# A change to a kernel

A Trainium2 kernel in raw Bass. Each change is traced through the code before it is run; then its result is given, and at the end why.

## The inputs

From the reference program:

~~~python
kernel_name = 'mk_recurrent_d1_jaxref_r4_cca3bb'
_drawn_inputs = setup_inputs
def setup_inputs(seed: int=0):
    np.random.seed(seed)
    _w = jnp.asarray
    def _L0_attn_setup():
        import jax, jax.numpy as jnp
        import numpy as np
        BATCH, SEQ, D_MODEL, N_HEADS, D_HEAD = (2, 512, 512, 16, 128)
        ATTN_SCALE = np.sqrt(D_HEAD).astype(np.float32)
        IGNORE = jnp.float32(-100000.0)
        key = jax.random.key(seed)
        ks = jax.random.split(key, 5)
        init = 1.0 / np.sqrt(D_MODEL)
        return {'x': jax.random.normal(ks[0], (BATCH, SEQ, D_MODEL), jnp.float32), 'W_Q': jax.random.normal(ks[1], (N_HEADS, D_MODEL, D_HEAD), jnp.float32) * init, 'W_K': jax.random.normal(ks[2], (N_HEADS, D_MODEL, D_HEAD), jnp.float32) * init, 'W_V': jax.random.normal(ks[3], (N_HEADS, D_MODEL, D_HEAD), jnp.float32) * init, 'W_O': jax.random.normal(ks[4], (N_HEADS, D_HEAD, D_MODEL), jnp.float32) * init, 'b_Q': jnp.zeros((N_HEADS, D_HEAD), jnp.float32), 'b_K': jnp.zeros((N_HEADS, D_HEAD), jnp.float32), 'b_V': jnp.zeros((N_HEADS, D_HEAD), jnp.float32), 'b_O': jnp.zeros((D_MODEL,), jnp.float32)}
    _L0_attn_in = _L0_attn_setup()
    def _L0_ffn_setup():
        import jax, jax.numpy as jnp
        import numpy as np
        HIDDEN = 512
        INTER = 1408
        B, S = (2, 512)
        def _ternary(key, shape):
            return jax.random.randint(key, shape, -1, 2).astype(jnp.float32)
        key = jax.random.key(seed)
        ks = jax.random.split(key, 7)
        x = jax.random.normal(ks[0], (B, S, HIDDEN), dtype=jnp.float32)
        gate_w = _ternary(ks[1], (INTER, HIDDEN))
        up_w = _ternary(ks[2], (INTER, HIDDEN))
        down_w = _ternary(ks[3], (HIDDEN, INTER))
        gate_s = jax.random.uniform(ks[4], (INTER,), minval=0.01, maxval=0.1, dtype=jnp.float32)
        up_s = jax.random.uniform(ks[5], (INTER,), minval=0.01, maxval=0.1, dtype=jnp.float32)
        down_s = jax.random.uniform(ks[6], (HIDDEN,), minval=0.01, maxval=0.1, dtype=jnp.float32)
        return {'x': x, 'gate_w': gate_w, 'up_w': up_w, 'down_w': down_w, 'gate_s': gate_s, 'up_s': up_s, 'down_s': down_s}
    _L0_ffn_in = _L0_ffn_setup()
    _d = {'L0_attn_x': _L0_attn_in['x'], 'L0_attn_W_Q': _L0_attn_in['W_Q'], 'L0_attn_W_K': _L0_attn_in['W_K'], 'L0_attn_W_V': _L0_attn_in['W_V'], 'L0_attn_W_O': _L0_attn_in['W_O'], 'L0_attn_b_Q': _L0_attn_in['b_Q'], 'L0_attn_b_K': _L0_attn_in['b_K'], 'L0_attn_b_V': _L0_attn_in['b_V'], 'L0_attn_b_O': _L0_attn_in['b_O'], 'L0_ffn_gate_w': _L0_ffn_in['gate_w'], 'L0_ffn_up_w': _L0_ffn_in['up_w'], 'L0_ffn_down_w': _L0_ffn_in['down_w'], 'L0_ffn_gate_s': _L0_ffn_in['gate_s'], 'L0_ffn_up_s': _L0_ffn_in['up_s'], 'L0_ffn_down_s': _L0_ffn_in['down_s']}
    _x0 = _d['L0_attn_x']
    _d['L0_attn_x'] = jax.random.normal(jax.random.fold_in(jax.random.key(seed), 1), (4, 512, 512), dtype=_x0.dtype)
    del _x0
    return _d
def setup_inputs(seed=0):
    import zlib
    import numpy as np
    out = dict(_drawn_inputs(seed))
    spreads = {'L0_attn_b_Q': (0.0, 0.315),
     'L0_attn_b_K': (0.0, 0.8),
     'L0_attn_b_V': (0.0, 0.1),
     'L0_attn_b_O': (0.0, 0.1)}
    factors = {}
    for name, (base, spread) in spreads.items():
        noise = np.random.default_rng([zlib.crc32(name.encode()), seed]).standard_normal(out[name].shape)
        drawn = base * np.exp(spread * noise) if base else spread * noise
        out[name] = jnp.asarray(drawn.astype(out[name].dtype))
    for name, factor in factors.items():
        out[name] = (out[name] * factor).astype(out[name].dtype)
    return out
~~~

## The kernel

This version passes the check below. Parts that the changes do not touch are left out, as marked.

~~~python
from contextlib import ExitStack
import concourse.bass as bass
from concourse import mybir
ALU = mybir.AluOpType
ACT = mybir.ActivationFunctionType
AX_X = mybir.AxisListType.X
F32 = mybir.dt.float32
F16 = mybir.dt.float16
ds = bass.ds
P = 128
B, S, D = 4, 512, 512
T = B * S
H, E = 16, 128
F = 1408
KT = D // P
TT = S // P
MT = F // P
# ... lines 18 to 23 stand in the diff
SCORE_SCALE = float(E) ** -0.5 / WS ** 2
MASKED = -1.0e5 / SCORE_SCALE
EPS = 1e-5
# ... lines 27 to 44 stand in the diff
    out_tiles = out.rearrange("(t p) d -> t p d", p=P)
    parked = nc.dram_tensor("parked_silu", (T, D), F32, kind="Internal").ap()
    parked_chunks = parked.rearrange("(c t p) d -> c p t d", t=TT, p=P)
    parked_tiles = parked.rearrange("(t p) d -> t p d", p=P)
    with ExitStack() as ctx:
        def sb(name, shape, dt):
            return ctx.enter_context(nc.sbuf_tensor(name, shape, dt))
        def sem(name):
            return ctx.enter_context(nc.semaphore(name))
        group = 2 * SLICES * 512
        arena = sb("arena", [P, 69632], F16)
        def carve(at, size, dt=F16):
            part = arena[:, at:at + size * (2 if dt == F32 else 1)]
            return (part.bitcast(F32) if dt == F32 else part), at + size * (2 if dt == F32 else 1)
        fw, at = carve(group, 2 * MT * 3 * 512)
        FW = [fw.rearrange("p (s m w n) -> p s m w n", s=2, m=MT, w=3)[:, part] for part in (0, 1)]
        x_in, at = carve(at, TT * D, F32)
        ffn_in, at = carve(at, 2 * 3 * 512, F32)
        silu_gate, at = carve(at, S, F32)
        hidden, at = carve(at, S, F32)
        ht, at = carve(at, 2 * 3 * S)
        ffn_out, at = carve(at, TT * D, F32)
        x_in = x_in.rearrange("p (t d) -> p t d", t=TT)
        ffn_in = ffn_in.rearrange("p (s w n) -> p s w n", s=2, w=3)
        HT = [ht.rearrange("p (a s n) -> p a s n", a=2, s=3)[:, part] for part in (0, 1)]
# ... lines 70 to 85 stand in the diff
        silu_again = silu_again.rearrange("p (s d) -> p s d", s=2)
        XT = [sb(f"XT_{n}", [P, KT, T], F16) for n in ("hi", "lo")]
        V = [sb(f"V_{n}", [P, 2, TT, HG * E], F16) for n in ("hi", "lo")]
        Q = [sb(f"Q_{n}", [P, S], F16) for n in ("hi", "lo")]
        K = [sb(f"K_{n}", [P, S], F16) for n in ("hi", "lo")]
        w_in = sb("w_in", [P, 2, 512], F32)
        ident = sb("ident", [P, P], F32)
        mask = sb("mask", [P, 2, P], F32)
        cols_in = sb("cols_in", [P, 3 * H + 2 * MT], F32)
        biases = sb("biases", [P, 3 * H], F32)
        ffn_scales = sb("ffn_scales", [P, 2 * MT], F32)
        b_o_rows = sb("b_o_rows", [P, D], F32)
        down_rows = sb("down_rows", [P, D], F32)
        ones = sb("ones", [P, 1], F32)
        lo_abs = sb("lo_abs", [P, 3 * 512], F16)
        lo_sums = sb("lo_sums", [P, MT], F32)
# ... lines 102 to 110 left out
        rstd = sb("rstd", [P, TT], F32)
        row_max = sb("row_max", [P, TT], F32)
        neg_max = sb("neg_max", [P, TT], F32)
        row_sum = sb("row_sum", [P, TT], F32)
# ... lines 115 to 123 stand in the diff
        const_scaled = sem("const_scaled")
        blank_ok = sem("blank_ok")
        ident_ok = sem("ident_ok")
        x_loaded = [sem(f"x_loaded{i}") for i in range(TT)]
# ... lines 128 to 148 left out
        down_mm = sem("down_mm")
        down_scaled = sem("down_scaled")
        down_silu = sem("down_silu")
        park_done = sem("park_done")
# ... lines 153 to 174 stand in the diff
        acc_ready = sem("acc_ready")
        tail_loaded = [sem("tail_loaded0"), sem("tail_loaded1")]
        last_loaded = sem("last_loaded")
        base_mul = sem("base_mul")
        base_ok = sem("base_ok")
        last_mm = sem("last_mm")
# ... lines 181 to 184 left out
        tail_add = sem("tail_add")
        stored = [sem("stored0"), sem("stored1")]
        def w_at(owner, part, sl, col=0, width=512):
            at = ((owner // SLICES) % 2) * group + (part * SLICES * 512 + sl * 512 + col)
            return W[:, ds(at, width)]
        def head_of(u):
            return (u // SLICES) * HG + u % HG
        def bias_of(kind, u):
            return biases[:, ds(head_of(u) + kind * H, 1)]
        block = ctx.enter_context(nc.Block())
        @block.sync
        def _(sp):
            def load_x(c):
                for t in range(TT):
                    sp.dma_start(x_in[:, t], x_tiles[TT * c + t]).then_inc(x_loaded[t], 16)
            load_x(0)
            for m in range(2):
                sp.dma_start(ffn_in[:, m], ffn_w[m]).then_inc(ffn_loaded[m], 16)
            sp.dma_start(cols_in[:], cols).then_inc(const_loaded, 16)
            sp.dma_start(down_rows[:], down_s.partition_broadcast(P)).then_inc(const_loaded, 16)
            sp.dma_start(b_o_rows[:], b_o.partition_broadcast(P)).then_inc(const_loaded, 16)
            sp.wait_ge(xt_mm, KT)
            load_x(1)
            with sp.Fori(1, MT // 2) as i:
                for par in range(2):
                    sp.wait_ge(fw_lo, 3 * (2 * i + par - 1))
                    sp.dma_start(ffn_in[:, par], ffn_w[2 * i + par]).then_inc(ffn_loaded[par], 16)
            sp.wait_ge(fw_lo, 3 * (MT - 2))
            sp.dma_start(ffn_in[:, 0], ffn_w[MT - 1]).then_inc(ffn_loaded[0], 16)
            for c in range(2, B):
# ... lines 215 to 246 stand in the diff
            nc.gpsimd.memset(ident[:], 0.0).then_inc(blank_ok, 1)
            nc.gpsimd.memset(mask[:], 0.0).then_inc(blank_ok, 1)
            nc.gpsimd.memset(ones[:], 1.0).then_inc(ident_ok, 1)
            pool.wait_ge(blank_ok, 2)
            nc.gpsimd.affine_select(out=ident[:], in_=ident[:], compare_op=ALU.not_equal, fill=1.0, base=0,
# ... lines 252 to 255 left out
            nc.gpsimd.tensor_scalar(ffn_scales[:], cols_in[:, 3 * H:], 1.0 / WS, None, ALU.mult).then_inc(const_scaled, 1)
            nc.gpsimd.tensor_scalar(biases[:], cols_in[:, 0:3 * H], WS, None, ALU.mult).then_inc(const_scaled, 1)
            nc.gpsimd.tensor_scalar(down_rows[:], down_rows[:], 1.0 / WS, None, ALU.mult).then_inc(const_scaled, 1)
            pool.wait_ge(score_mm, 1)
# ... lines 260 to 283 stand in the diff
                for n, k in enumerate(tiles):
                    for i, (a, b) in enumerate(passes):
                        mm = nc.tensor.matmul(out, stationary(a, k), moving(b, k),
                                              start=first and n == 0 and i == 0,
                                              stop=last and n == len(tiles) - 1 and i == len(passes) - 1)
                return mm
            def transpose_x(c, k):
                to = xt_bank(c, k)
                if k >= 2 and to is XB[k % 2]:
                    pe.wait_ge(xt_lo, KT * c + k - 1)
                for t in range(TT):
                    if k == 0:
                        pe.wait_ge(xn_ok, TT * c + t + 1)
                    tr = nc.tensor.transpose(to[:, t * P:(t + 1) * P], x_in[:, t, k * P:(k + 1) * P], ident[:])
                tr.then_inc(xt_mm, 1)
            def project_ffn(bank_, w, c, m, exact, tiles=range(KT), first=True, last=True):
# ... lines 300 to 302 left out
            def down(c, m, slot, tiles, start, stop, exact):
                for t in tiles:
                    if start and not (isinstance(c, int) and c == 0):
                        pe.wait_ge(down_scaled, TT * (c - 1) + t + 1)
                    mm = product(DOWN[t][:], lambda a, _: HT[a][:, slot, t * P:(t + 1) * P],
                                 lambda b, _: FW[b][:, m, 2, :], [0], start, stop,
                                 EXACT_MOVING if exact else PASSES)
                    if stop:
                        mm.then_inc(down_mm, 1)
            def step(c, m, slot, before, exact, split_weights=False):
# ... lines 313 to 316 left out
                if isinstance(m, int) and m == 0:
                    pe.wait_ge(xt_lo, KT * (c + 1))
# ... lines 319 to 329 left out
            def end_chunk(c, exact):
                for k in range(2, KT):
                    transpose_x(c + 1, k)
                step(c, MT - 1, 2, (c, MT - 2, 1), exact)
                step(c + 1, 0, 0, (c, MT - 1, 2), exact)
            def later_chunks(exact):
                step(0, 9, 1, (0, 8, 0), exact)
                end_chunk(0, exact)
                with pe.Fori(1, B - 1) as c:
                    step(c, 1, 1, (c, 0, 0), exact)
# ... lines 340 to 342 left out
                    steps(c, 6, 10, exact)
                    end_chunk(c, exact)
                step(B - 1, 1, 1, (B - 1, 0, 0), exact)
# ... lines 346 to 359 stand in the diff
                transpose_x(0, k)
            pe.wait_ge(fw_lo, 1)
            for k in range(KT):
                pe.wait_ge(xt_lo, k + 1)
                mm = project_ffn(GATE, 0, 0, 0, False, [k], k == 0, k == KT - 1)
            mm.then_inc(gate_mm, 1)
            pe.wait_ge(fw_lo, 2)
            project_ffn(UP, 1, 0, 0, False).then_inc(up_mm, 1)
            step(0, 1, 1, (0, 0, 0), False, True)
# ... lines 369 to 372 left out
            pe.wait_ge(lo_summed, MT)
            pe.wait_ge(xt_lo, KT + 1)
            nc.tensor.matmul(XB[0][0:1, 0:MT], ones[:], lo_sums[:], start=True, stop=True).then_inc(lo_mm, 1)
            step(0, 8, 0, (0, 7, 1), False, True)
            def project_head(bank_, sl, n, signal):
# ... lines 378 to 386 stand in the diff
                    mm = product(SC[b_][:, col:col + width], lambda a, _: Q[a][:, i * P:(i + 1) * P],
# ... lines 388 to 431 stand in the diff
                later_chunks(True)
                pe.wait_ge(w_lo, SLICES)
                attention_begins(True)
            with pe.Else():
# ... lines 436 to 470 stand in the diff
                act.wait_ge(ffn_loaded[par], 16 * (m // 2 + 1))
                for w in range(3):
                    nc.scalar.activation(FW[0][:, m, w, :], ffn_in[:, par, w], ACT.Copy, scale=WS).then_inc(fw_hi, 1)
                if not (isinstance(m, int) and m == 0):
                    sum_lo(m - 1)
            def sum_lo(m):
                act.wait_ge(fw_lo, 3 * m + 3)
                if not (isinstance(m, int) and m == 0):
                    act.wait_ge(lo_summed, m)
                nc.scalar.activation(lo_abs[:], FW[1][:, m].rearrange("p w n -> p (w n)"), ACT.Abs,
                                     accum_out=lo_sums[:, ds(m, 1)]).then_inc(lo_summed, 1)
            def split_attn(sl):
                act.wait_ge(w_loaded, 16 * (sl + 1))
                nc.scalar.activation(w_at(sl, 0, sl % SLICES), w_in[:, sl % 2], ACT.Copy, scale=WS).then_inc(w_hi, 1)
# ... lines 485 to 487 left out
            def split_x(c, k):
                act.wait_ge(xt_mm, KT * c + k + 1)
                nc.scalar.activation(XT[0][:, k, ds(c * S, S)], xt_bank(c, k)[:], ACT.Copy).then_inc(xt_hi, 1)
            def silu_down(c, tiles):
                for t in tiles:
                    act.wait_ge(down_scaled, TT * c + t + 1)
                    nc.scalar.activation(ffn_out[:, t], ffn_out[:, t], ACT.Silu).then_inc(down_silu, 1)
            def park(c):
                act.wait_ge(down_silu, TT * (c + 1))
                act.dma_start(parked_chunks[c], ffn_out).then_inc(park_done, 16)
            def step(c, m, slot, down_of=None):
                n = MT * c + m
                act.wait_ge(gate_mm, n + 1)
                nc.scalar.activation(silu_gate, GATE[:], ACT.Silu, scale=ffn_scales[:, ds(m, 1)]).then_inc(gate_silu, 1)
# ... lines 502 to 504 left out
                nc.scalar.activation(HT[0][:, slot], hidden, ACT.Copy).then_inc(ht_hi, 1)
# ... lines 506 to 538 left out
            sum_lo(MT - 1)
            step(0, 8, 0)
            step(0, 9, 1)
            end_chunk(0)
            for c in range(1, B):
                step(c, 1, 1)
                if c < B - 1:
                    root(c + 1)
                    steps(c, 2, 6)
                    split_x(c + 1, 0)
                    split_x(c + 1, 1)
                    steps(c, 6, 10)
# ... lines 551 to 562 stand in the diff
                    width = (i + 1) * P
                    e = nc.scalar.activation(probs[:, at:at + width], SC[b_][:, col:col + width], ACT.Exp,
# ... lines 565 to 607 stand in the diff
            def split_ffn(m, par, parts=range(3)):
                for w in parts:
                    dve.wait_ge(fw_hi, 3 * m + w + 1)
                    nc.vector.scalar_tensor_tensor(out=FW[1][:, m, w, :], in0=ffn_in[:, par, w], scalar=WS,
                                                   in1=FW[0][:, m, w, :], op0=ALU.mult,
                                                   op1=ALU.subtract).then_inc(fw_lo, 1)
            def split_attn(sl):
                dve.wait_ge(w_hi, sl + 1)
                nc.vector.scalar_tensor_tensor(out=w_at(sl, 1, sl % SLICES), in0=w_in[:, sl % 2], scalar=WS,
                                               in1=w_at(sl, 0, sl % SLICES), op0=ALU.mult,
                                               op1=ALU.subtract).then_inc(w_lo, 1)
            def normalise(c):
# ... lines 620 to 626 left out
                nc.vector.tensor_scalar(var_eps[:], moments[:, :, 1], EPS, None, ALU.add).then_inc(var_ok, 1)
# ... lines 628 to 630 left out
                nc.vector.tensor_tensor(newton_a[:], rstd0[:], rstd0[:], ALU.mult).then_inc(rstd_step, 1)
                dve.wait_ge(rstd_step, 4 * c + 2)
                nc.vector.scalar_tensor_tensor(out=newton_b[:], in0=newton_a[:], scalar=-0.5, in1=var_eps[:],
                                               op0=ALU.mult, op1=ALU.mult).then_inc(rstd_step, 1)
                dve.wait_ge(rstd_step, 4 * c + 3)
                nc.vector.scalar_tensor_tensor(out=rstd[:], in0=newton_b[:], scalar=1.5, in1=rstd0[:],
                                               op0=ALU.add, op1=ALU.mult).then_inc(rstd_step, 1)
                dve.wait_ge(rstd_step, 4 * c + 4)
                for t in range(TT):
                    nc.vector.tensor_scalar(x_in[:, t], x_in[:, t], moments[:, t, 0:1], rstd[:, t:t + 1],
                                            ALU.subtract, ALU.mult).then_inc(xn_ok, 1)
            def split_x(c, k):
                dve.wait_ge(xt_hi, KT * c + k + 1)
                nc.vector.tensor_tensor(XT[1][:, k, ds(c * S, S)], xt_bank(c, k)[:], XT[0][:, k, ds(c * S, S)],
                                        ALU.subtract).then_inc(xt_lo, 1)
            def scale_down(c, tiles):
                for t in tiles:
                    dve.wait_ge(down_mm, TT * c + t + 1)
                    if t == 0 and not (isinstance(c, int) and c == 0):
                        dve.wait_ge(park_done, 16 * c)
                    nc.vector.tensor_tensor(ffn_out[:, t], DOWN[t][:], down_rows[:], ALU.mult).then_inc(down_scaled, 1)
            def step(c, m, slot, down_of=None):
# ... lines 653 to 660 left out
                nc.vector.tensor_tensor(HT[1][:, slot], hidden, HT[0][:, slot], ALU.subtract).then_inc(ht_lo, 1)
# ... lines 662 to 695 left out
            nc.vector.tensor_reduce(lo_total[:], XB[0][0:1, 0:MT], AX_X, ALU.add).then_inc(lo_known, 1)
            dve.wait_ge(lo_known, 1)
            nc.vector.tensor_scalar(exact_flag[:], lo_total[:], 0.0, None, ALU.is_equal).then_inc(lo_known, 1)
            step(0, 8, 0)
            step(0, 9, 1)
            end_chunk(0)
            for c in range(1, B):
                step(c, 1, 1)
                if c < B - 1:
                    normalise(c + 1)
                    steps(c, 2, 6)
                    split_x(c + 1, 0)
                    split_x(c + 1, 1)
                    steps(c, 6, 10)
# ... lines 710 to 724 stand in the diff
                    nc.vector.tensor_tensor(SC[b_][:, col:col + blocks * P], SC[b_][:, col:col + blocks * P],
                                            mask[:, 0:blocks, :].rearrange("p b k -> p (b k)"),
                                            ALU.add).then_inc(masked, 1)
                dve.wait_ge(masked, 3 * n + 3)
                for i, b_, col, _ in SCORE_TILES:
                    r = nc.vector.reduce_max(row_max[:, i:i + 1], SC[b_][:, col:col + (i + 1) * P], AX_X)
# ... lines 731 to 797 stand in the diff
                    dve.wait_ge(base_ok, TT)
                dve.wait_ge(last_mm, t + 1)
                nc.vector.scalar_tensor_tensor(out=silu_last[:, t], in0=LAST[t][:], scalar=WS ** -2,
                                               in1=silu_last[:, t], op0=ALU.mult, op1=ALU.mult).then_inc(last_mul, 1)
                dve.wait_ge(last_mul, t + 1)
                nc.vector.tensor_tensor(silu_last[:, t], silu_last[:, t], acc[:, TAIL + t],
                                        ALU.add).then_inc(last_sum, 1)
def kernel(L0_attn_x, L0_attn_W_Q, L0_attn_W_K, L0_attn_W_V, L0_attn_W_O, L0_attn_b_Q, L0_attn_b_K, L0_attn_b_V,
# ... lines 806 to 809 left out
    x = np.ascontiguousarray(L0_attn_x).reshape(T, D)
    def up_like(w):
        return np.asarray(w).reshape(MT, P, KT, P).transpose(0, 3, 2, 1).reshape(MT, P, 1, 512)
    down = np.asarray(L0_ffn_down_w).T.reshape(MT, P, 1, D)
# ... lines 814 to 817 left out
    attn_w = np.ascontiguousarray(np.concatenate(
# ... lines 819 to 830 left out
~~~

## The check

Each version is built for the chip and then run in the instruction-level simulator with its race detector on. The run must end, and the outputs must be finite and agree with the reference within bounds. A version can fail by a data race, a semaphore race, a deadlock, NaN or inf, wrong values, a read of memory that it has not written, or a refusal by the build. The simulator fills memory that was never written with NaN and refuses most reads of bytes that still belong to an earlier tile.

## Change 1, to the kernel above

~~~diff
--- before.py
+++ after.py
@@ -18,6 +18,7 @@
 HG = 4
 NU = B * H
 TAIL = T // P - TT
+TAIL_ADDED = (H // HG - 1) * (T // P)
 SLICES = 4 * KT
 V_SL, Q_SL, K_SL, O_SL = 0, KT, 2 * KT, 3 * KT
 WS = 16.0
@@ -27,18 +28,11 @@
 SCORE_TILES = [(3, 0, 0, 0), (2, 1, 0, 512), (0, 1, 384, 896), (1, 2, 0, 1024)]
 P_AT = {i: at for i, _, _, at in SCORE_TILES}
 DIAGONALS = [(0, 384, 1), (1, 256, 2), (2, 128, 1)]
-KEY_TILES = [(0, 0, 0, 0), (1, 1, 0, 512), (3, 1, 384, 896), (2, 2, 0, 1024)]
-BANK_SPANS = [(0, 512), (512, 512), (1024, 256)]
+PT_ROWS, PT_COLS = 2 * TT, TT
 PW = 1280
 PASSES = ((0, 0), (0, 1), (1, 0))
 EXACT_STATIONARY = ((0, 0), (0, 1))
 EXACT_MOVING = ((0, 0), (1, 0))
-def a0_before(u):
-    return 3 + 2 * u
-def a1_before(u, when):
-    return {"early": 3 + u, "middle": 2 * u - 1, "late": 59 + u}[when]
-def slot_of(m):
-    return m % 2 if m < MT - 1 else 2
 def build(nc, x, ffn_w, attn_w, cols, b_o, down_s, out):
     x_chunks = x.rearrange("(c t p) d -> c p t d", t=TT, p=P)
     x_tiles = x.rearrange("(t p) d -> t p d", p=P)
@@ -70,16 +64,18 @@
         ffn_out = ffn_out.rearrange("p (t d) -> p t d", t=TT)
         W, at = carve(0, 2 * group)
         z, at = carve(at, 2 * 2 * HG * S)
-        pt, at = carve(at, 2 * PW)
+        p_split, at = carve(at, 2 * PW)
+        pt, at = carve(at, PT_ROWS * PT_COLS * P)
         probs, at = carve(at, PW, F32)
         acc, at = carve(at, (T // P) * D, F32)
-        x_again, at = carve(at, 2 * D, F32)
-        silu_again, at = carve(at, 2 * D, F32)
         Z = [z.rearrange("p (s b h n) -> p s b h n", s=2, b=2, h=HG)[:, part] for part in (0, 1)]
-        PT = [pt.rearrange("p (s n) -> p s n", s=2)[:, part] for part in (0, 1)]
+        pt_rows = pt.rearrange("p (r n) -> p r n", r=PT_ROWS)
+        pt_blocks = pt.rearrange("p (b k) -> p b k", k=P)
         acc = acc.rearrange("p (t d) -> p t d", d=D)
         x_last, at = carve(0, TT * D, F32)
         silu_last, at = carve(at, TT * D, F32)
+        x_again, at = carve(at, 2 * D, F32)
+        silu_again, at = carve(at, 2 * D, F32)
         x_last = x_last.rearrange("p (t d) -> p t d", t=TT)
         silu_last = silu_last.rearrange("p (t d) -> p t d", t=TT)
         x_again = x_again.rearrange("p (s d) -> p s d", s=2)
@@ -115,9 +111,11 @@
         inv_sum = sb("inv_sum", [P, TT], F32)
         bank = [ctx.enter_context(nc.psum_tensor(f"bank{i}", [P, 512], F32)) for i in range(8)]
         GATE, UP, XB, DOWN = bank[0], bank[1], bank[2:4], bank[4:8]
-        A0, A1, SC, TR = bank[2], bank[3], [bank[0], bank[1], bank[4]], bank[5:8]
-        ZB = TR[0]
-        LAST = [A1, A0, SC[0], SC[1]]
+        QB, KB, VB, OB = bank[2], bank[3], bank[1], bank[7]
+        SC, ZB = [bank[0], bank[4], bank[5]], bank[6]
+        LAST = [QB, KB, VB, OB]
+        def v_bank(t):
+            return SC[0] if isinstance(t, int) and t == 1 else VB
         def xt_bank(c, k):
             return bank[2 + k] if isinstance(c, int) and c == 0 else XB[k % 2]
         const_loaded = sem("const_loaded")
@@ -153,22 +151,27 @@
         w_loaded = sem("w_loaded")
         w_hi = sem("w_hi")
         w_lo = sem("w_lo")
-        a0_mm = sem("a0_mm")
-        a1_mm = sem("a1_mm")
-        a0_hi = sem("a0_hi")
-        a1_hi = sem("a1_hi")
-        a0_lo = sem("a0_lo")
-        a1_lo = sem("a1_lo")
+        q_mm = sem("q_mm")
+        q_hi = sem("q_hi")
+        q_lo = sem("q_lo")
+        k_mm = sem("k_mm")
+        k_hi = sem("k_hi")
+        k_lo = sem("k_lo")
+        v_mm = sem("v_mm")
+        v_hi = sem("v_hi")
+        v_lo = sem("v_lo")
+        out_mm = sem("out_mm")
+        out_added = sem("out_added")
         score_mm = sem("score_mm")
         masked = sem("masked")
         maxed = sem("maxed")
         negated = sem("negated")
         exp_ok = sem("exp_ok")
         inverted = sem("inverted")
-        probs_ok = sem("probs_ok")
-        t_mm = sem("t_mm")
-        t_hi = sem("t_hi")
-        t_lo = sem("t_lo")
+        p_hi = sem("p_hi")
+        p_lo = sem("p_lo")
+        transposing = sem("transposing")
+        pt_ok = sem("pt_ok")
         z_mm = sem("z_mm")
         z_hi = sem("z_hi")
         z_lo = sem("z_lo")
@@ -215,32 +218,27 @@
                 sp.wait_ge(xt_mm, KT * c)
                 load_x(c)
             sp.dma_start(w_in[:, 0], attn_w[0]).then_inc(w_loaded, 16)
-            with sp.Fori(1, B * SLICES) as sl:
+            with sp.Fori(1, SLICES + 1) as sl:
                 sp.wait_ge(w_lo, sl)
                 sp.dma_start(w_in[:, sl % 2], attn_w[sl]).then_inc(w_loaded, 16)
-            sp.wait_ge(park_done, 16 * B)
-            for par in range(2):
-                sp.dma_start(x_again[:, par], x_tiles[par]).then_inc(tail_loaded[par], 16)
-                sp.dma_start(silu_again[:, par], parked_tiles[par]).then_inc(tail_loaded[par], 16)
-            def store(tile, par, i):
-                sp.wait_ge(tail_add, tile + 1)
-                sp.dma_start(out_tiles[tile], silu_again[:, par]).then_inc(stored[par], 16)
-            with sp.Fori(0, TAIL // 2 - 1) as i:
-                for par in range(2):
-                    store(2 * i + par, par, i)
-                    sp.wait_ge(stored[par], 16 * (i + 1))
-                    sp.dma_start(x_again[:, par], x_tiles[2 * i + par + 2]).then_inc(tail_loaded[par], 16)
-                    sp.dma_start(silu_again[:, par], parked_tiles[2 * i + par + 2]).then_inc(tail_loaded[par], 16)
-            sp.wait_ge(a1_lo, a1_before(56, "middle"))
-            sp.dma_start(x_last, x_chunks[B - 1]).then_inc(last_loaded, 16)
-            sp.dma_start(silu_last, parked_chunks[B - 1]).then_inc(last_loaded, 16)
-            for par in range(2):
-                store(TAIL - 2 + par, par, TAIL // 2 - 1)
+            def transpose_probs(n):
+                if not (isinstance(n, int) and n == 0):
+                    sp.wait_ge(z_mm, n)
+                for g, (i, _, _, at) in enumerate(SCORE_TILES):
+                    sp.wait_ge(p_lo, TT * n + g + 1)
+                    sp.sem_inc(transposing, 1)
+                    sp.dma_start_transpose(out=pt_rows[:, 0:2 * (i + 1), i * P:(i + 1) * P],
+                                           in_=p_split[:, 2 * at:2 * (at + (i + 1) * P)]).then_inc(pt_ok, 16)
+            transpose_probs(0)
+            with sp.Fori(SLICES + 1, B * SLICES) as sl:
+                sp.wait_ge(w_lo, sl)
+                sp.dma_start(w_in[:, sl % 2], attn_w[sl]).then_inc(w_loaded, 16)
+                transpose_probs(sl - SLICES)
+            with sp.Fori((B - 1) * SLICES, NU) as n:
+                transpose_probs(n)
             for t in range(TT):
                 sp.wait_ge(last_sum, t + 1)
                 sp.dma_start(out_tiles[TAIL + t], silu_last[:, t]).then_inc(last_stored, 16)
-            for par in range(2):
-                sp.wait_ge(stored[par], 16 * (TAIL // 2))
             sp.wait_ge(last_stored, 16 * TT)
         @block.gpsimd
         def _(pool):
@@ -260,24 +258,45 @@
             pool.wait_ge(park_done, 16 * B)
             with pool.Fori(0, T // P) as t:
                 nc.gpsimd.tensor_copy(acc[:, t], b_o_rows[:]).then_inc(acc_ready, 1)
-            def finish(t, par, turns, adder, added):
+            def load_tail(t, par):
+                pool.dma_start(x_again[:, par], x_tiles[t]).then_inc(tail_loaded[par], 16)
+                pool.dma_start(silu_again[:, par], parked_tiles[t]).then_inc(tail_loaded[par], 16)
+            def finish(t, par, turns):
                 pool.wait_ge(tail_loaded[par], 32 * turns)
-                pool.wait_ge(adder, added)
+                pool.wait_ge(out_added, TAIL_ADDED + t + 1)
                 nc.gpsimd.tensor_tensor(silu_again[:, par], acc[:, t], silu_again[:, par],
                                         ALU.mult).then_inc(tail_mul, 1)
                 pool.wait_ge(tail_mul, t + 1)
                 nc.gpsimd.tensor_tensor(silu_again[:, par], silu_again[:, par], x_again[:, par],
                                         ALU.add).then_inc(tail_add, 1)
-            with pool.Fori(0, 4) as i:
+                pool.wait_ge(tail_add, t + 1)
+                pool.dma_start(out_tiles[t], silu_again[:, par]).then_inc(stored[par], 16)
+            def refill(t, par, turns):
+                pool.wait_ge(stored[par], 16 * turns)
+                load_tail(t, par)
+            pool.wait_ge(v_mm, TAIL_ADDED)
+            pool.wait_ge(q_mm, TAIL_ADDED)
+            for par in range(2):
+                load_tail(par, par)
+            with pool.Fori(0, TT // 2) as i:
                 for par in range(2):
-                    finish(2 * i + par, par, i + 1, a1_lo, a1_before(2 * i + par + 53, "middle"))
-            for t in range(8, TAIL):
-                finish(t, t % 2, t // 2 + 1, a0_lo, a0_before(t + 53) - (t == TAIL - 1))
+                    finish(2 * i + par, par, i + 1)
+                    refill(2 * i + par + 2, par, i + 1)
+            pool.dma_start(x_last, x_chunks[B - 1]).then_inc(last_loaded, 16)
+            pool.dma_start(silu_last, parked_chunks[B - 1]).then_inc(last_loaded, 16)
+            with pool.Fori(TT // 2, TAIL // 2 - 1) as i:
+                for par in range(2):
+                    finish(2 * i + par, par, i + 1)
+                    refill(2 * i + par + 2, par, i + 1)
+            for par in range(2):
+                finish(TAIL - 2 + par, par, TAIL // 2)
             pool.wait_ge(last_loaded, 32)
             for t in range(TT):
                 nc.gpsimd.tensor_tensor(acc[:, TAIL + t], acc[:, TAIL + t], silu_last[:, t], ALU.mult).then_inc(base_mul, 1)
                 pool.wait_ge(base_mul, t + 1)
                 nc.gpsimd.tensor_tensor(acc[:, TAIL + t], acc[:, TAIL + t], x_last[:, t], ALU.add).then_inc(base_ok, 1)
+            for par in range(2):
+                pool.wait_ge(stored[par], 16 * (TAIL // 2))
         @block.tensor
         def _(pe):
             def product(out, stationary, moving, tiles, first=True, last=True, passes=PASSES):
@@ -346,14 +365,12 @@
                 steps(B - 1, 2, 10, exact)
                 step(B - 1, MT - 1, 2, (B - 1, MT - 2, 1), exact)
             def attention_begins(exact):
-                project_head(A0, Q_SL, 0, a0_mm)
-                project_head(A1, K_SL, 0, a1_mm)
-                pe.wait_ge(a0_lo, 1)
-                project_v(A0, 0, a0_mm)
+                project_head(QB, Q_SL, 0, q_mm)
+                project_head(KB, K_SL, 0, k_mm)
                 pe.wait_ge(ht_lo, MT * B)
+                project_v(0)
                 down(B - 1, MT - 1, 2, (0, 1), False, True, exact)
-                pe.wait_ge(a1_lo, 1)
-                project_v(A1, 1, a1_mm)
+                project_v(1)
                 down(B - 1, MT - 1, 2, (2, 3), False, True, exact)
             pe.wait_ge(ident_ok, 2)
             for k in range(KT):
@@ -378,9 +395,9 @@
                 xo = ((n // HG) % B) * S
                 product(bank_[:], lambda a, k: w_at(n, a, sl + k, (n % HG) * E, E),
                         lambda b, k: XT[b][:, k, ds(xo, S)], range(KT)).then_inc(signal, 1)
-            def project_v(bank_, t, signal):
-                product(bank_[:], lambda a, k: XT[a][:, k, ds((t % (T // P)) * P, P)],
-                        lambda b, k: w_at(t, b, V_SL + k), range(KT)).then_inc(signal, 1)
+            def project_v(t):
+                product(v_bank(t)[:], lambda a, k: XT[a][:, k, ds((t % (T // P)) * P, P)],
+                        lambda b, k: w_at(t, b, V_SL + k), range(KT)).then_inc(v_mm, 1)
             def scores():
                 for i, b_, col, _ in SCORE_TILES:
                     width = (i + 1) * P
@@ -388,44 +405,47 @@
                                  lambda b, _: K[b][:, 0:width], [0])
                     if i != 2:
                         mm.then_inc(score_mm, 1)
-            def transpose_probs(u):
-                pe.wait_ge(probs_ok, u + 1)
-                if not (isinstance(u, int) and u == 0):
-                    pe.wait_ge(z_lo, u)
-                for j, b_, col, _ in KEY_TILES:
-                    for i in range(j, TT):
-                        at = P_AT[i] + j * P
-                        tr = nc.tensor.transpose(TR[b_][:, col + (i - j) * P:col + (i - j + 1) * P],
-                                                 probs[:, at:at + P], ident[:])
-                    if j != 1:
-                        tr.then_inc(t_mm, 1)
             def weigh_v(u):
-                for n, (j, b_, _, at) in enumerate(KEY_TILES):
-                    pe.wait_ge(t_lo, 3 * u + b_ + 1)
-                    mm = product(ZB[:, j * P:], lambda a, _: V[a][:, (u // HG) % 2, j, ds((u % HG) * E, E)],
-                                 lambda b, _: PT[b][:, at:at + S - j * P], [0], n == 0, n == TT - 1)
+                pe.wait_ge(pt_ok, 16 * TT * (u + 1))
+                for j in range(TT):
+                    def moving(b, _):
+                        at = (TT * (j + 1) + (TT + 1) * j) if b else (TT + 1) * j
+                        step = TT + 1 if b else 1
+                        return pt_blocks[:, at:at + step * (TT - 1 - j) + 1:step, :]
+                    mm = product(ZB[:, j * P:].rearrange("p (i q) -> p i q", q=P),
+                                 lambda a, _: V[a][:, (u // HG) % 2, j, ds((u % HG) * E, E)],
+                                 moving, [0], j == 0, j == TT - 1)
                 mm.then_inc(z_mm, 1)
             def project_out(to, t, heads=range(HG), first=True, last=True):
                 return product(to, lambda a, j: Z[a][:, (t // TT) % 2, j, ds((t % TT) * P, P)],
                                lambda b, j: w_at(t, b, O_SL + j), heads, first, last)
-            def unit(u, when, more_w=True):
+            def unit(u, v=True, out=True, more_w=True):
                 if more_w:
                     pe.wait_ge(w_lo, u + 13)
-                pe.wait_ge(a0_lo, a0_before(u))
-                project_head(A0, Q_SL, u + 1, a0_mm)
-                pe.wait_ge(a1_lo, a1_before(u, when))
-                project_head(A1, K_SL, u + 1, a1_mm)
-                transpose_probs(u)
-                pe.wait_ge(a0_lo, a0_before(u) + 1)
-                if when == "late":
-                    project_out(A0[:], u - 4).then_inc(a0_mm, 1)
+                pe.wait_ge(q_lo, u + 1)
+                project_head(QB, Q_SL, u + 1, q_mm)
+                pe.wait_ge(k_lo, u + 1)
+                project_head(KB, K_SL, u + 1, k_mm)
+                if v:
+                    pe.wait_ge(v_lo, u + 4)
+                    project_v(u + 4)
+                if not (isinstance(u, int) and u == 0):
+                    pe.wait_ge(z_lo, u)
+                if out and not v:
+                    project_out_tile(u - 4)
+                pe.wait_ge(exp_ok, u + 1)
+                pe.wait_ge(q_lo, u + 2)
+                pe.wait_ge(k_lo, u + 2)
+                scores()
+                if out and v:
+                    project_out_tile(u - 4)
+                weigh_v(u)
+            def project_out_tile(t):
+                if isinstance(t, int) and t == 0:
+                    pe.wait_ge(down_scaled, TT * B)
                 else:
-                    project_v(A0, u + 4, a0_mm)
-                pe.wait_ge(a1_lo, a1_before(u, when) + 1)
-                scores()
-                if when == "middle":
-                    project_out(A1[:], u - 4).then_inc(a1_mm, 1)
-                weigh_v(u)
+                    pe.wait_ge(out_added, t)
+                project_out(OB[:], t).then_inc(out_mm, 1)
             pe.wait_ge(lo_known, 2)
             exact = pe.value_load(exact_flag[:], min_val=0, max_val=1)
             with pe.If(exact):
@@ -436,35 +456,36 @@
                 later_chunks(False)
                 pe.wait_ge(w_lo, SLICES)
                 attention_begins(False)
-            pe.wait_ge(a0_lo, 2)
-            project_v(A0, 2, a0_mm)
-            pe.wait_ge(down_scaled, TT * (B - 1) + 1)
+            pe.wait_ge(v_lo, 1)
+            project_v(2)
+            pe.wait_ge(v_lo, 2)
+            pe.wait_ge(down_scaled, TT * (B - 1) + 2)
             scores()
-            pe.wait_ge(a1_lo, 2)
-            project_v(A1, 3, a1_mm)
+            pe.wait_ge(v_lo, 3)
+            project_v(3)
             pe.wait_ge(down_scaled, TT * B)
-            unit(0, "early")
+            unit(0, out=False)
             with pe.Fori(1, 4) as u:
-                unit(u, "early")
-            with pe.Fori(4, 48) as u:
-                unit(u, "middle")
+                unit(u, out=False)
+            unit(4)
+            with pe.Fori(5, 48) as u:
+                unit(u)
             pe.wait_ge(w_lo, B * SLICES)
             with pe.Fori(48, 60) as u:
-                unit(u, "middle", more_w=False)
+                unit(u, more_w=False)
+            pe.wait_ge(v_lo, NU)
             with pe.Fori(60, 63) as u:
-                unit(u, "late", more_w=False)
-            pe.wait_ge(a0_lo, a0_before(63))
-            project_out(A0[:], 59).then_inc(a0_mm, 1)
-            transpose_probs(63)
+                unit(u, v=False, more_w=False)
+            pe.wait_ge(z_lo, NU - 1)
+            project_out_tile(59)
+            for t in range(TT):
+                if t == TT - 1:
+                    pe.wait_ge(out_added, 60)
+                project_out(LAST[t][:], 60 + t, range(HG - 1), last=False)
             weigh_v(63)
-            pe.wait_ge(a0_lo, a0_before(63) + 1)
-            for t in (0, 1):
-                project_out(LAST[t][:], 60 + t, range(HG - 1), last=False)
             pe.wait_ge(z_lo, NU)
-            for t in (0, 1):
+            for t in range(TT):
                 project_out(LAST[t][:], 60 + t, [HG - 1], first=False).then_inc(last_mm, 1)
-            for t in (2, 3):
-                project_out(LAST[t][:], 60 + t).then_inc(last_mm, 1)
         @block.scalar
         def _(act):
             def split_ffn(m, par):
@@ -551,12 +572,14 @@
                     end_chunk(c)
             steps(B - 1, 2, 10)
             step(B - 1, MT - 1, 2)
-            def split_head(kind, n, bank_, to, mm, mm_count, hi):
-                act.wait_ge(mm, mm_count)
-                nc.scalar.activation(to[0][:], bank_[:], ACT.Identity, bias=bias_of(kind, n)).then_inc(hi, 1)
-            def split_v(t, bank_, mm, mm_count, hi):
-                act.wait_ge(mm, mm_count)
-                nc.scalar.activation(V[0][:, (t // TT) % 2, t % TT, :], bank_[:], ACT.Copy).then_inc(hi, 1)
+            def split_heads(n):
+                act.wait_ge(q_mm, n + 1)
+                nc.scalar.activation(Q[0][:], QB[:], ACT.Identity, bias=bias_of(0, n)).then_inc(q_hi, 1)
+                act.wait_ge(k_mm, n + 1)
+                nc.scalar.activation(K[0][:], KB[:], ACT.Identity, bias=bias_of(1, n)).then_inc(k_hi, 1)
+            def split_v(t):
+                act.wait_ge(v_mm, t + 1)
+                nc.scalar.activation(V[0][:, (t // TT) % 2, t % TT, :], v_bank(t)[:], ACT.Copy).then_inc(v_hi, 1)
             def exps(n):
                 act.wait_ge(negated, n + 1)
                 for i, b_, col, at in SCORE_TILES:
@@ -565,43 +588,43 @@
                                              bias=neg_max[:, i:i + 1], scale=SCORE_SCALE,
                                              accum_out=row_sum[:, i:i + 1])
                 e.then_inc(exp_ok, 1)
-            def split_probs(u):
-                for b_, (at, width) in enumerate(BANK_SPANS):
-                    act.wait_ge(t_mm, 3 * u + b_ + 1)
-                    nc.scalar.activation(PT[0][:, at:at + width], TR[b_][:, 0:width], ACT.Copy).then_inc(t_hi, 1)
+            def split_probs(n):
+                if not (isinstance(n, int) and n == 0):
+                    act.wait_ge(pt_ok, 16 * TT * n)
+                act.wait_ge(inverted, n + 1)
+                for i, _, _, at in SCORE_TILES:
+                    width = (i + 1) * P
+                    nc.scalar.activation(p_split[:, 2 * at:2 * at + width], probs[:, at:at + width], ACT.Copy,
+                                         scale=inv_sum[:, i:i + 1]).then_inc(p_hi, 1)
             def split_z(u):
                 act.wait_ge(z_mm, u + 1)
                 nc.scalar.activation(Z[0][:, (u // HG) % 2, u % HG, :], ZB[:], ACT.Identity,
                                      bias=bias_of(2, u)).then_inc(z_hi, 1)
-            def unit(u, when, more_w=True):
-                split_head(0, u + 1, A0, Q, a0_mm, a0_before(u) + 1, a0_hi)
-                split_head(1, u + 1, A1, K, a1_mm, a1_before(u, when) + 1, a1_hi)
-                split_probs(u)
-                if when != "late":
-                    split_v(u + 4, A0, a0_mm, a0_before(u) + 2, a0_hi)
+            def unit(u, v=True, more_w=True):
+                split_heads(u + 1)
+                if v:
+                    split_v(u + 4)
                 if more_w:
                     split_attn(u + SLICES)
                 exps(u + 1)
+                split_probs(u + 1)
                 split_z(u)
-            split_head(0, 0, A0, Q, a0_mm, 1, a0_hi)
-            split_head(1, 0, A1, K, a1_mm, 1, a1_hi)
-            split_v(0, A0, a0_mm, 2, a0_hi)
+            split_heads(0)
+            split_v(0)
             silu_down(B - 1, (0, 1))
-            split_v(1, A1, a1_mm, 2, a1_hi)
+            split_v(1)
             silu_down(B - 1, (2, 3))
             park(B - 1)
-            split_v(2, A0, a0_mm, 3, a0_hi)
+            split_v(2)
             exps(0)
-            split_v(3, A1, a1_mm, 3, a1_hi)
-            with act.Fori(0, 4) as u:
-                unit(u, "early")
-            with act.Fori(4, 48) as u:
-                unit(u, "middle")
+            split_v(3)
+            split_probs(0)
+            with act.Fori(0, 48) as u:
+                unit(u)
             with act.Fori(48, 60) as u:
-                unit(u, "middle", more_w=False)
+                unit(u, more_w=False)
             with act.Fori(60, 63) as u:
-                unit(u, "late", more_w=False)
-            split_probs(63)
+                unit(u, v=False, more_w=False)
             split_z(63)
         @block.vector
         def _(dve):
@@ -710,15 +733,18 @@
                     end_chunk(c)
             steps(B - 1, 2, 10)
             step(B - 1, MT - 1, 2)
-            def split_head(kind, n, bank_, to, hi, hi_count, lo):
-                dve.wait_ge(hi, hi_count)
-                nc.vector.scalar_tensor_tensor(out=to[1][:], in0=bank_[:], scalar=bias_of(kind, n), in1=to[0][:],
-                                               op0=ALU.add, op1=ALU.subtract).then_inc(lo, 1)
-            def split_v(t, bank_, hi, hi_count, lo):
-                dve.wait_ge(hi, hi_count)
+            def split_heads(n):
+                dve.wait_ge(q_hi, n + 1)
+                nc.vector.scalar_tensor_tensor(out=Q[1][:], in0=QB[:], scalar=bias_of(0, n), in1=Q[0][:],
+                                               op0=ALU.add, op1=ALU.subtract).then_inc(q_lo, 1)
+                dve.wait_ge(k_hi, n + 1)
+                nc.vector.scalar_tensor_tensor(out=K[1][:], in0=KB[:], scalar=bias_of(1, n), in1=K[0][:],
+                                               op0=ALU.add, op1=ALU.subtract).then_inc(k_lo, 1)
+            def split_v(t):
+                dve.wait_ge(v_hi, t + 1)
                 at = (t // TT) % 2
-                nc.vector.tensor_tensor(V[1][:, at, t % TT, :], bank_[:], V[0][:, at, t % TT, :],
-                                        ALU.subtract).then_inc(lo, 1)
+                nc.vector.tensor_tensor(V[1][:, at, t % TT, :], v_bank(t)[:], V[0][:, at, t % TT, :],
+                                        ALU.subtract).then_inc(v_lo, 1)
             def maxima(n):
                 for b_, col, blocks in DIAGONALS:
                     dve.wait_ge(score_mm, 3 * n + b_ + 1)
@@ -731,67 +757,63 @@
                 r.then_inc(maxed, 1)
                 dve.wait_ge(maxed, n + 1)
                 nc.vector.tensor_scalar(neg_max[:], row_max[:], -SCORE_SCALE, None, ALU.mult).then_inc(negated, 1)
-            def normalise_probs(n):
+            def invert_sums(n):
                 dve.wait_ge(exp_ok, n + 1)
                 nc.vector.reciprocal(inv_sum[:], row_sum[:]).then_inc(inverted, 1)
-                dve.wait_ge(inverted, n + 1)
-                for i, _, _, at in SCORE_TILES:
-                    r = nc.vector.tensor_scalar(probs[:, at:at + (i + 1) * P], probs[:, at:at + (i + 1) * P],
-                                                inv_sum[:, i:i + 1], None, ALU.mult)
-                r.then_inc(probs_ok, 1)
-            def split_probs(u):
-                for b_, (at, width) in enumerate(BANK_SPANS):
-                    dve.wait_ge(t_hi, 3 * u + b_ + 1)
-                    nc.vector.tensor_tensor(PT[1][:, at:at + width], TR[b_][:, 0:width], PT[0][:, at:at + width],
-                                            ALU.subtract).then_inc(t_lo, 1)
+            def split_probs(n):
+                for g, (i, _, _, at) in enumerate(SCORE_TILES):
+                    width = (i + 1) * P
+                    dve.wait_ge(p_hi, TT * n + g + 1)
+                    nc.vector.scalar_tensor_tensor(out=p_split[:, 2 * at + width:2 * (at + width)],
+                                                   in0=probs[:, at:at + width], scalar=inv_sum[:, i:i + 1],
+                                                   in1=p_split[:, 2 * at:2 * at + width],
+                                                   op0=ALU.mult, op1=ALU.subtract).then_inc(p_lo, 1)
             def split_z(u):
                 dve.wait_ge(z_hi, u + 1)
                 at = (u // HG) % 2
                 nc.vector.scalar_tensor_tensor(out=Z[1][:, at, u % HG, :], in0=ZB[:], scalar=bias_of(2, u),
                                                in1=Z[0][:, at, u % HG, :], op0=ALU.add,
                                                op1=ALU.subtract).then_inc(z_lo, 1)
-            def add_out(t, bank_, mm, mm_count, lo):
-                dve.wait_ge(mm, mm_count)
+            def add_out(t):
+                dve.wait_ge(out_mm, t + 1)
                 o = t % (T // P)
-                nc.vector.scalar_tensor_tensor(out=acc[:, o], in0=bank_[:], scalar=WS ** -2, in1=acc[:, o],
-                                               op0=ALU.mult, op1=ALU.add).then_inc(lo, 1)
-            def unit(u, when, more_w=True):
-                split_head(0, u + 1, A0, Q, a0_hi, u + 64 if when == "late" else a0_before(u) + 1, a0_lo)
-                split_head(1, u + 1, A1, K, a1_hi, 4 + u, a1_lo)
-                split_probs(u)
-                if when == "late":
-                    add_out(u - 4, A0, a0_mm, a0_before(u) + 2, a0_lo)
-                else:
-                    split_v(u + 4, A0, a0_hi, a0_before(u) + 2, a0_lo)
+                nc.vector.scalar_tensor_tensor(out=acc[:, o], in0=OB[:], scalar=WS ** -2, in1=acc[:, o],
+                                               op0=ALU.mult, op1=ALU.add).then_inc(out_added, 1)
+            def unit(u, v=True, out=True, more_w=True):
+                split_heads(u + 1)
+                if v:
+                    split_v(u + 4)
                 if more_w:
                     split_attn(u + SLICES)
+                if out and not v:
+                    add_out(u - 4)
                 maxima(u + 1)
-                if when == "middle":
-                    add_out(u - 4, A1, a1_mm, a1_before(u, when) + 2, a1_lo)
-                normalise_probs(u + 1)
+                invert_sums(u + 1)
+                if out and v:
+                    add_out(u - 4)
+                split_probs(u + 1)
                 split_z(u)
-            split_head(0, 0, A0, Q, a0_hi, 1, a0_lo)
-            split_head(1, 0, A1, K, a1_hi, 1, a1_lo)
-            split_v(0, A0, a0_hi, 2, a0_lo)
+            split_heads(0)
+            split_v(0)
             scale_down(B - 1, (0, 1))
-            split_v(1, A1, a1_hi, 2, a1_lo)
+            split_v(1)
             scale_down(B - 1, (2, 3))
-            split_v(2, A0, a0_hi, 3, a0_lo)
+            split_v(2)
             dve.wait_ge(ident_ok, 2)
             maxima(0)
-            split_v(3, A1, a1_hi, 3, a1_lo)
-            normalise_probs(0)
+            split_v(3)
+            invert_sums(0)
+            split_probs(0)
             with dve.Fori(0, 4) as u:
-                unit(u, "early")
+                unit(u, out=False)
             dve.wait_ge(acc_ready, T // P)
             with dve.Fori(4, 48) as u:
-                unit(u, "middle")
+                unit(u)
             with dve.Fori(48, 60) as u:
-                unit(u, "middle", more_w=False)
+                unit(u, more_w=False)
             with dve.Fori(60, 63) as u:
-                unit(u, "late", more_w=False)
-            add_out(59, A0, a0_mm, a0_before(63) + 1, a0_lo)
-            split_probs(63)
+                unit(u, v=False, more_w=False)
+            add_out(59)
             split_z(63)
             for t in range(TT):
                 if t == 0:
~~~

### Trace

1. Hunks in order.
- Constants: adds `TAIL_ADDED` = 3·16 = 48, `PT_ROWS` = 8 and `PT_COLS` = 4; drops `KEY_TILES`, `BANK_SPANS`, `a0_before`, `a1_before`, `slot_of`.
- Arena: adds `p_split`, enlarges `pt`, and moves `x_again`/`silu_again` behind `silu_last`.
- PSUM: QB=2, KB=3, VB=1, OB=7, SC=0/4/5, ZB=6; `v_bank(1)` is bank 0.
- Semaphores: one family per stream, plus `p_hi`, `p_lo`, `pt_ok`, `transposing`.
- sync: DMA transposes replace the tail traffic.
- gpsimd: takes over tail loads and stores.
- tensor: no PE transposes of probs; `weigh_v` reads `pt_blocks`; new `unit` and ending.
- scalar and vector: split normalised probs before the transpose; new orders.

2. Arena in F16 elements. W 0–32768, z to 40960, `p_split` to 43520, `pt` (8·4·128 = 4096) to 47616, probs to 50176, acc to 66560, under 69632. Overlay 0: `x_last` 0–4096, `silu_last` to 8192, `x_again` to 10240, `silu_again` to 12288. The earlier phase has fw at 16384–50176, x_in to 54272, ffn_in to 60416, silu_gate and hidden to 62464, ht to 65536, ffn_out to 69632.

3. Is probs written while FW is read? `FW[1][:, 10, 2]` is 49664–50176, inside probs. `exps(0)` waits `negated`, which needs scores issued on PE after the last `down`, and matmuls complete in program order. The z, `p_split`, `pt` and W-buffer-1 writes come later still. acc now covers ht and part of ffn_out; gpsimd fills it after `park_done` 64, which follows every down product, its scaling and the Silu. The overlap is ordered.

4. Opening banks. `project_v(0)` writes bank 1 (UP) after `ht_lo` 44, past the last UP and GATE reads; `project_v(1)` uses bank 0. Down tiles occupy 4–7. `scores()` writes 0, 4, 5 after `v_lo` 2 and `down_scaled` 14, covering the readers of banks 0, 4, 5. Q and K of head 0 are ready because Vector issues them before `split_v(0)`. `weigh_v(0)` writes bank 6 after `down_scaled` 16. The first output tile, bank 7, waits the same through `project_out_tile(0)` in the plain-integer `unit(4)`.

5. Does the opening order hang? Vector: heads, v0, down 0–1, v1, down 2–3, v2, maxima, v3, invert, split. PE: `v_lo` 1 → v2; `v_lo` 2 → scores; `v_lo` 3 → v3. Scalar runs exps(0) before v3 and `split_probs(0)` after. Each wait names something earlier on its producer, so it proceeds.

6. Transpose layout. Group i of `p_split` holds i+1 hi blocks, then i+1 lo blocks. The transpose puts block r at `pt_rows[:, r, i*P:]`, block number 4r+i. Hi key j is 4j+i, so i=j starts at 5j with step 1. Lo key j is 4(i+1+j)+i, starting at 9j+4 with step 5. The code has `(TT+1)*j` and `TT*(j+1)+(TT+1)*j` = 9j+4, step 5. For j=0 lo: 4, 9, 14, 19. For j=3: 31, the last of 32. Only i≥j is read, all written. The j=0 product covers the whole bank under `start`, so later j's accumulate correctly.

7. Transpose legality. The Trainium skill's DMA page wants HWDGE, an SBUF destination, a 2-byte dtype, partitions in multiples of 16 and 32-byte alignment: SP, F16, 128 partitions and multiples of 256 bytes satisfy that. Its warning about two transposing streams does not bite, as only SP transposes. Whether the builder takes the 3-D output is not settled by the skill.

8. `pt_ok` ambiguity: four transposes of 16 share it. PE waits 64(u+1), the full total. Transposes of n wait `z_mm` ≥ n, which follows PE's wait for 64n, so rounds never mix. `pt` is rewritten only after `weigh_v(n-1)`; Scalar overwrites `p_split` after 64n. `transposing` is only incremented, by SP, and no printed wait uses it.

9. Softmax buffers. Scalar waits `inverted`; Vector's read of `inv_sum` follows `p_hi`, which follows Scalar's wait, so its own reciprocal is visible. `inv_sum` is rewritten after `exp_ok` n+2, issued after Scalar's `split_probs(n)`. probs is rewritten after `negated` n+2, behind Vector's `split_probs(n)`. `row_sum` is protected by `inverted`. No hole here.

10. SP against the weight stream. Slices 1–16 load first, then trip sl=17 waits `w_lo` 17 (unit 0), loads 17 and runs transposes of 1, needing `z_mm` 1 and `p_lo` 5–8 from unit 0. Unit 1 needs slice 17, already loaded. Middle trip sl=40: `w_lo` 40 is unit 23, transposes of 24 come from unit 23, and unit 24 needs slice 40. Last trip 63 does transposes of 47; the third loop does 48–63. No cycle. PE's `w_lo` u+13 covers use: unit 15 needs K slices to 27, so 28, exactly met.

11. Units. At u=4: QB needs `q_lo` 5, V tile 8 goes to VB after `v_lo` 8, `z_lo` 4 covers heads 0–3 for output tile 0, and scores wait `exp_ok` 5. Writing V tile u+4 replaces tile u−4, whose users end at unit u−1 at the latest. Z's slot is reused eight units later, after its output tiles. At u=60–62 output tiles 56–58 precede scores; Vector adds them before maxima, matching. `v_lo` 64 is reached by unit 59.

12. Ending. `z_lo` 63 allows tile 59 and heads 0–2 of tiles 60–63. QB and KB are free by `q_lo`/`k_lo` 64 in unit 62, VB by `v_lo` 64, OB by `out_added` 60, which Vector gives before `split_z(63)`. `weigh_v(63)` needs `pt_ok` 4096; head 3 waits `z_lo` 64. Each LAST bank has its own group.

13. Tail overlay. `x_again` lies on lo V slices and `silu_again` on lo Q slices of W buffer 0. Their last users are V tile 47 and head 47, guarded by `v_mm` 48 and `q_mm` 48. `x_last`/`silu_last` cover all hi slices, including O; their load follows `finish(3)`, i.e. `out_added` 52, past output tile 47. `finish(t)` waits 49+t, the last group's add. Refills wait `stored` 16·turns and loads wait 32·turns: tiles 0–3, 4–9, then 10–11 at turn 6. Final waits are `stored` 96 per parity.

14. Removed names: no printed line still uses them; `slot_of` could only matter in unprinted lines, which decide nothing here.

15. Weighing: every ordering followed closes. The riskiest new access is `x_again`/`silu_again` over live weight storage, closed by `pool.wait_ge(v_mm, TAIL_ADDED)` and `pool.wait_ge(q_mm, TAIL_ADDED)`. The residual risk is builder acceptance of the transpose. The forecast is a pass.

Verdict before the run: it passes the check (chance of passing: 80 in 100).

### Result

The version passed the check.

## Why change 1 passed

A near version failed with a data race:

~~~text
RaceCondition: Single-core race (core 0)
READ(arena) without proper synchronization with prior op WRITE(arena) which is Activation instruction #970, but this READ is only synchronized with Activation instructions through #965.
Prior Instruction I-5975 : ACT Activation out=[dt.float16@arena_set:R[Activation_tmp_5973][[69632, 128], [1, 512]]] in=[dt.float32@bank6_set:[[512, 128], [1, 512]], dt.float32@biases_set:R[Activation_tmp_5957][[48, 128], [1, 1]], 1, 0] func=ActivationFunctionType.Identity  update:S[z_hi]++1
[cut]
~~~

From that version to this one:

~~~diff
--- before.py
+++ after.py
@@ -430,4 +430,6 @@
                     pe.wait_ge(v_lo, u + 4)
                     project_v(u + 4)
+                if not (isinstance(u, int) and u == 0):
+                    pe.wait_ge(z_lo, u)
                 if out and not v:
                     project_out_tile(u - 4)
@@ -436,6 +438,4 @@
                 pe.wait_ge(k_lo, u + 2)
                 scores()
-                if not (isinstance(u, int) and u == 0):
-                    pe.wait_ge(z_lo, u)
                 if out and v:
                     project_out_tile(u - 4)
~~~

The weakest place is the first late trip, u = 60, where `project_out_tile(u - 4)` moves ahead of `scores()`. Output tile 56 reads Z of heads 56–59, so it needs `z_lo` 60. The line that gives it is `pe.wait_ge(z_lo, u)`, which now stands before both calls of `project_out_tile`.

In the near version that wait stood after `scores()`. For `v=True` it still preceded the output product. For `v=False` the product came first, and the tensor engine had only `z_lo` 59 from unit 59. The other waits do not help: `q_lo` 61, `k_lo` 61 and `v_lo` 64 all come before `split_z(59)` on Vector, and so does `out_added` 56.

The message fits. The unsynchronised write is an Identity activation from bank6 that raises `z_hi`, which is `split_z`. The reader is cut off; likely it is the product of tile 56. `out_added` 56 follows `invert_sums(60)`, which knows the last exp of unit 59. After that exp Scalar issues four `split_probs` activations and then `split_z(59)`, five on, as #970 is from #965.

The rule, from the message and the code, is that a read of what another engine wrote needs a wait that covers its last writer. Tiles 57 and 58 were already covered by unit 60's later wait.

On a chip. No chip run of this version is shown, and a pass in the simulator leaves that open.

The trace in hindsight. Step 11 came nearest: it covers heads 0–3 with `z_lo` 4 at u = 4 and notes that "output tiles 56–58 precede scores", but it does not count `z_lo` 60 for tile 56, the place where the near version broke. Step 15 names the tail overlay as the riskiest access instead. The result settles step 7's doubt: the build accepted the transposes. Step 14's "which decide nothing here" rested on left-out lines; the pass bears it out.

To carry over. When a read is moved earlier in only one branch of a shared unit, count the producer's semaphore on the first trip of that branch; here tile 56 at u = 60 needs `z_lo` 60 before `project_out_tile`.
